# A change to a kernel

A Trainium2 kernel in raw Bass. Each change is traced through the code before it is run; then its result is given, and at the end why.

## The inputs

From the reference program:

~~~python
kernel_name = 'mk_cond_seq_d2_seqx_r4_8fc394'
~~~

The reference program's inputs, by name, type and shape:

~~~text
x: float32 [64, 64, 256]
cond_1024: float32 [64, 256]
mask_BxS_bf0: bool [64, 64]
L0_cond_w_adaln1: float32 [512, 256]
L0_cond_b_adaln1: float32 [512]
L0_cond_w_adaln2: float32 [512, 256]
L0_cond_b_adaln2: float32 [512]
L0_cond_wq: float32 [256, 256]
L0_cond_bq: float32 [256]
L0_cond_wk: float32 [256, 256]
L0_cond_bk: float32 [256]
L0_cond_wv: float32 [256, 256]
L0_cond_bv: float32 [256]
L0_cond_wo: float32 [256, 256]
L0_cond_bo: float32 [256]
L0_cond_w1: float32 [1024, 256]
L0_cond_b1: float32 [1024]
L0_cond_w2: float32 [256, 1024]
L0_cond_b2: float32 [256]
L1_cond_Wc: float32 [256, 1536]
L1_cond_bc: float32 [1536]
L1_cond_Wq: float32 [256, 256]
L1_cond_bq: float32 [256]
L1_cond_Wk: float32 [256, 256]
L1_cond_bk: float32 [256]
L1_cond_Wv: float32 [256, 256]
L1_cond_bv: float32 [256]
L1_cond_Wo: float32 [256, 256]
L1_cond_bo: float32 [256]
L1_cond_W1: float32 [256, 1024]
L1_cond_b1: float32 [1024]
L1_cond_W2: float32 [1024, 256]
L1_cond_b2: float32 [256]
~~~

## The kernel

This version passes the check below. Parts that the changes do not touch are left out, as marked.

~~~python
from contextlib import ExitStack
import numpy as np
import concourse.bass as bass
from concourse import mybir
from concourse.alu_op_type import AluOpType as ALU
ACT = mybir.ActivationFunctionType
AX = mybir.AxisListType
F32 = mybir.dt.float32
F32R = mybir.dt.float32r
U8 = mybir.dt.uint8
P = 128
B, S, H = 64, 64, 256
NH = 16
HD = H // NH
MLP = 1024
EPS = 1e-5
GB = 4
G = GB * S
T = G // P
C = H // P
NG = B // GB
HC = MLP // P
HP = HC // 2
ROUNDS = NG // 2 - 1
HT = 4
RT = 2
PAIR = 2 * (HD + 1)
NPAIR = NH // 2
# ... lines 29 to 37 left out
COLS, NCOLS = {}, 0
# ... lines 39 to 43 left out
class Unit:
    def __init__(self, r, c):
        self.static = isinstance(r, int)
        self.index = 4 * r + c
        self.layer = c % 4 // 2
        self.stream = c % 2
        self.turn = r + c // 4
        self.group = 2 * r + 2 * (c // 4) + c % 2
def build(nc, x, cond_t, mask, pieces, cols, rows, ident_in, out):
    ctx = ExitStack()
    with ctx:
        def sb(name, shape, dt=F32):
            return ctx.enter_context(nc.sbuf_tensor(name, shape, dt))
# ... lines 57 to 63 left out
        wvo = [[sb(f"wvo{l}{h}", [P, C, 2 * H], F32R) for h in ("hi", "lo")] for l in range(2)]
        w1 = [[sb(f"w1{l}{h}", [P, 2, C, MLP // 2], F32R) for h in ("hi", "lo")] for l in range(2)]
        w2 = [[sb(f"w2{l}{h}", [P, HC, H], F32R) for h in ("hi", "lo")] for l in range(2)]
        ring = sb("ring", [P, RING, PIECE])
        ident = sb("ident", [P, P])
        col = sb("col", [P, NCOLS])
        row = sb("row", [P, len(ROWS), H])
        mask8 = sb("mask8", [P, NG * T, S], U8)
# ... lines 72 to 77 stand in the diff
        xres = [sb(f"xres{s}", [P, T, H]) for s in "AB"]
        xout = sb("xout", [P, T, H])
        gate_rows = xout[0:B, :, :]
        part = [sb(f"part{w}", [P, T, H]) for w in range(2)]
        gate = [sb(f"gate{w}", [P, T, H]) for w in range(2)]
# ... lines 83 to 87 left out
        mod = [sb(f"mod{w}", [P, C, G]) for w in range(2)]
        nrm = [[sb(f"nrm{w}{h}", [P, C, G], F32R) for h in ("hi", "lo")] for w in range(2)]
        maskf = sb("maskf", [P, T, S])
        qt = sb("qt", [P, C, G])
        kt = sb("kt", [P, C, G])
        kheads = sb("kheads", [P, C, HT, G])
        vt = sb("vt", [P, T, H])
        vswap = sb("vswap", [P, T, H])
        vpairs = sb("vpairs", [P, GB, NPAIR, PAIR])
        prob = sb("prob", [P, T, RT, C * HT, S])
        top = sb("top", [P, T, RT, C * HT])
        probt = sb("probt", [P, T, RT, 4, P])
        inv = sb("inv", [P, T, NH])
        yn = sb("yn", [P, T, H])
        yt = [sb(f"yt{h}", [P, C, G], F32R) for h in ("hi", "lo")]
        hid = sb("hid", [P, 2, 2, G])
        ht = [sb(f"ht{h}", [P, HC, G], F32R) for h in ("hi", "lo")]
# ... lines 105 to 123 stand in the diff
                eng.wait_ge(s[name], per * (u.index - back) + k)
        def await_group(eng, name, u, back=0, per=1, k=1):
            if not u.static or u.group >= back:
                eng.wait_ge(s[name], per * (u.group - back) + k)
        def await_alone(eng, name, u, back=0, per=1, k=1):
            if not u.static or u.index >= back:
                eng.wait_ge(s[name], per * (u.index - back) + k)
# ... lines 131 to 149 stand in the diff
            return ap.bitcast(F32)
        def split_parts(name):
            kind, l = name[:2], int(name[2])
            if kind == "qk":
                return [w[:, :, :].rearrange("p c n -> p (c n)") for w in wqk[l]]
            if kind == "vo":
                return [w[:, :, :].rearrange("p c n -> p (c n)") for w in wvo[l]]
            part_no = "ab".index(name[3])
# ... lines 158 to 161 left out
        def await_piece(eng, name):
            n = PIECES.index(name)
            eng.wait_ge(s[f"piece_in{n % RING}"], 16 * (n // RING) + 16)
        def staged(name):
            return ring[:, PIECES.index(name) % RING, :]
        def run_slots(eng, slot):
# ... lines 168 to 170 left out
            with eng.Fori(1, ROUNDS) as i:
                for q in range(1, 5):
                    slot(Unit(i, q), Unit(i, q - 1), Unit(i, q + 1))
            for q in range(1, 4):
                slot(Unit(ROUNDS, q), Unit(ROUNDS, q - 1), Unit(ROUNDS, q + 1) if q < 3 else None)
            slot(None, Unit(ROUNDS, 3), None)
        block = ctx.enter_context(nc.Block())
        @block.sync
# ... lines 179 to 186 stand in the diff
                for half in range(2):
                    sp.dma_start(gate[w][64 * half:64 * half + 64, :, :],
                                 gates_g[u.group, w, half].partition_broadcast(64)).then_inc(s[f"gate_in{w}"], 16)
            def load_piece(n):
                if n >= RING:
                    old = PIECES[n - RING]
                    if old in ADAPTIVE:
                        sp.wait_ge(s["ada_mm"], ADAPTIVE.index(old) + 1)
                    else:
                        sp.wait_ge(s["w_hi"], SPLIT.index(old) + 1)
                        sp.wait_ge(s["w_lo"], SPLIT.index(old) + 1)
                sp.dma_start(ring[:, n % RING, :], pieces[n]).then_inc(s[f"piece_in{n % RING}"], 16)
            load_x(Unit(0, 0))
            sp.dma_start(ident[:, :], ident_in).then_inc(s["const_in"], 16)
            sp.dma_start(cond[:, :, :], cond_t.rearrange("(c p) b -> p c b", p=P)).then_inc(s["const_in"], 16)
            sp.dma_start(col[:, :], cols).then_inc(s["const_in"], 16)
            load_piece(0)
            load_piece(1)
            sp.dma_start(row[:, :, :], rows.partition_broadcast(P)).then_inc(s["const_in"], 16)
# ... lines 206 to 212 left out
            sp.wait_ge(s["ada_read"], ADA_READS)
            sp.dma_start(gates_dram.rearrange("w b f -> b w f"), gate_rows[:, :, :]).then_inc(s["gate_out"], 16)
            sp.wait_ge(s["gate_out"], 16)
            def swap_values(u):
                await_unit(sp, "v_done", u)
                await_unit(sp, "vpairs_done", u, back=1, per=4, k=4)
                for half in range(2):
                    sp.dma_start(vswap[64 * half:64 * half + 64, :, :], vt[64 - 64 * half:128 - 64 * half, :, :])\
                      .then_inc(s["v_swapped"], 16)
            def slot(a, m, nx):
                if a is not None:
                    swap_values(a)
                if m is not None and m.layer == 1:
                    load_gate(1, m)
# ... lines 227 to 233 stand in the diff
                    if q in (2, 3):
                        load_x(Unit(i, q + 2))
                    slot(Unit(i, q), Unit(i, q - 1), Unit(i, q + 1))
            slot(Unit(0, 0), None, Unit(0, 1))
            round_(0)
            with sp.Fori(1, ROUNDS) as i:
# ... lines 240 to 243 left out
            sp.wait_ge(s["out_stored"], 16 * NG)
        @block.tensor
        def _(pe):
            def product(o, n_k, lhs, rhs, moving=False, lo_wait=None):
                for k in range(n_k):
                    for weight in range(2):
                        pair = (weight, 0) if moving else (0, weight)
                        pe.matmul(o, lhs(k, pair[0]), rhs(k, pair[1]), start=(k == 0 and weight == 0), stop=False)
                if lo_wait is not None:
                    lo_wait()
# ... lines 254 to 259 stand in the diff
                    for c in range(C):
                        mm = pe.transpose(bk[:, c * G + t * P:c * G + (t + 1) * P],
                                          src[:, t, c * P:(c + 1) * P], ident[:, :])
                return mm
            def turn_norm0(u):
                await_unit(pe, "xn0", u, per=T, k=T)
                turn(xn[0], b_turn).then_inc(s["turned0"], 1)
            def adaptive(name):
                n = ADAPTIVE.index(name)
                await_piece(pe, name)
                if n:
                    pe.wait_ge(s["ada_read"], sum(READS[:n]))
# ... lines 272 to 275 left out
                for j in FEATURE_CHUNKS[name]:
                    for k in range(C):
                        mm = pe.matmul(b_mlp[:, j * B:(j + 1) * B], w[:, k, j * P:(j + 1) * P], cc[:, k, :],
                                       start=(k == 0), stop=(k == C - 1))
                if name in GATE_COLUMNS:
                    a = GATE_COLUMNS[name]
                    for k in range(C):
                        mm = pe.matmul(b_mlp[0:B, 256:512], cc[:, k, :], w[:, k, a:a + H],
                                       start=(k == 0), stop=(k == C - 1))
                mm.then_inc(s["ada_mm"], 1)
            def project(u):
                w, x_ = wqk[u.layer], nrm[0]
                await_unit(pe, "hi0", u)
                for which, name, free in ((1, "k_mm", "pt_dve"), (0, "q_mm", "pt_act")):
                    await_unit(pe, free, u, back=1, per=T, k=1)
                    for c in range(C):
                        a = which * H + c * P
                        mm = product(b_mix[which][:, c * G:(c + 1) * G], C, lambda k, h: w[h][:, k, a:a + P],
                                     lambda k, h: x_[h][:, k, :], moving=True,
                                     lo_wait=lambda: which == 1 and c == 0 and await_unit(pe, "lo0", u))
# ... lines 296 to 321 stand in the diff
            def hidden(u, a):
# ... lines 323 to 358 stand in the diff
                    mm.then_inc(s["pt_mm"], 1)
            def values(u, t):
                for r in range(RT):
                    if t == 0 and r == 0:
                        await_alone(pe, "vpairs_done", u, per=4, k=4)
                    await_alone(pe, ("pt_act", "pt_dve")[r], u, per=T, k=t + 1)
                    for q in range(4):
                        pair = 4 * (q // 2) + 2 * r + q % 2
                        for j in range(2):
                            mm = pe.matmul(b_y[t][64 * j:64 * j + 64, pair * PAIR:(pair + 1) * PAIR],
                                           probt[:, t, r, q, 64 * j:64 * j + 64], vpairs[:, 2 * t + j, pair, :],
                                           start=True, stop=True)
                mm.then_inc(s["pv_mm"], 1)
            def turn_y(u):
                await_unit(pe, "y_done", u, per=T, k=T)
# ... lines 374 to 384 stand in the diff
            def slot(a, m, nx):
                first = m is None
                if a is not None:
# ... lines 388 to 398 stand in the diff
                if first:
                    for name in ADAPTIVE[1:]:
                        adaptive(name)
                if a is not None:
                    turn_probs(a, m, 0)
# ... lines 404 to 416 stand in the diff
            run_slots(pe, slot)
        @block.scalar
        def _(act):
            def split_hi(name):
# ... lines 421 to 427 stand in the diff
                    await_unit(act, "v_mm", u, back=1)
                act.activation(nrm[w][0][:, :, :], mod[w][:, :, :], ACT.Copy).then_inc(s[f"hi{w}"], 1)
            act.wait_ge(s["const_in"], 16 * CONSTS)
            act.activation(silu_cond[:, :, :], cond[:, :, :], ACT.Silu).then_inc(s["silu"], 1)
            for name in PIECES[:EARLY]:
                if name in SPLIT:
                    split_hi(name)
            norm_hi(0, Unit(0, 0))
            def slot(a, m, nx):
                if a is not None:
                    for name, dst in (("k", kt), ("q", qt)):
                        await_unit(act, f"{name}_mm", a)
                        if name == "q":
                            await_unit(act, "score_mm", a, back=1, per=4, k=4)
                        else:
                            await_unit(act, "kheads_done", a, back=1, per=HT, k=HT)
                        for c in range(C):
                            act.activation(dst[:, c, :], b_mix["qk".index(name)][:, c * G:(c + 1) * G], ACT.Identity,
                                           bias=c_(f"b{name}{a.layer}", c)).then_inc(s[f"{name}_done"], 1)
                if m is not None:
                    norm_hi(1, m)
# ... lines 449 to 461 stand in the diff
                    for name in PIECES[EARLY:]:
                        if name in SPLIT:
                            split_hi(name)
                if a is not None:
                    for t in range(T):
                        for r in range(RT):
                            await_unit(act, "shifted", a, per=4, k=2 * t + r + 1)
                            act.activation(prob[:, t, r], prob[:, t, r], ACT.Exp, scale=SCORE_SCALE[a.layer])\
                               .then_inc(s["exp_done"], 1)
                    for t in range(T):
                        await_unit(act, "pt_mm", a, per=4, k=2 * t + 1)
                        await_unit(act, "pv_mm", a, back=1, per=T, k=T)
                        act.activation(probt[:, t, 0], b_pt[t][0][:, :].rearrange("p (q n) -> p q n", q=4), ACT.Copy)\
                           .then_inc(s["pt_act"], 1)
                    await_unit(act, "y_turned", a)
                    await_unit(act, "wo_mm", a, back=1)
# ... lines 478 to 483 stand in the diff
            def split_lo(name):
                dve.wait_ge(s["w_hi"], SPLIT.index(name) + 1)
                hi, lo = split_parts(name)
                dve.tensor_tensor(lo, staged(name), raw(hi), ALU.subtract).then_inc(s["w_lo"], 1)
            def adaptive(name):
                n = ADAPTIVE.index(name)
                dve.wait_ge(s["ada_mm"], n + 1)
                for j, (dst, chunk, plus) in FEATURE_TARGETS(name, scale, shift).items():
                    dve.tensor_scalar(dst[:, chunk, :], b_mlp[:, j * B:(j + 1) * B], c_(name, j), plus,
                                      ALU.add, ALU.add).then_inc(s["ada_read"], 1)
                if name in GATE_COLUMNS:
# ... lines 495 to 503 stand in the diff
                await_unit(dve, f"aggr{w}", u, per=T, k=T)
                dve.tensor_scalar(var_eps[w][:, :], moments[w][:, :, 1], EPS, None, ALU.add).then_inc(s[f"var{w}"], 1)
            def normed(w, u, src):
                await_unit(dve, f"rstd{w}", u)
                await_unit(dve, f"turned{w}", u, back=1)
                for t in range(T):
                    dve.tensor_scalar(xn[w][:, t, :], src[:, t, :], moments[w][:, t, 0:1], rstd[w][:, t:t + 1],
# ... lines 511 to 542 stand in the diff
                else:
                    await_unit(dve, "v_done", u)
                    await_unit(dve, "pv_mm", u, back=1, per=T, k=T)
                for odd in range(2):
                    half = slice(64 * odd, 64 * odd + 64)
# ... lines 548 to 555 stand in the diff
                    await_unit(dve, "score_mm", u, per=4, k=k)
                    await_unit(dve, "pt_mm", u, back=1, per=4, k=4)
                    if u.layer == 0:
                        dve.tensor_tensor(dst, src, maskf[:, t, :].unsqueeze(1).broadcast_to([P, C * HT, S]),
                                          ALU.add).then_inc(s["masked"], 1)
                        await_group(dve, "masked", u, per=4, k=k)
                        src = dst
                    dve.tensor_reduce(top[:, t, r, :], src, AX.X, ALU.max).then_inc(s["topped"], 1)
                    await_unit(dve, "topped", u, per=4, k=k)
                    dve.tensor_tensor(dst, src, top[:, t, r, :].unsqueeze(2).broadcast_to([P, C * HT, S]),
                                      ALU.subtract).then_inc(s["shifted"], 1)
            dve.memset(vpairs[:, :, :, :], 0.0).then_inc(s["dve_ready"], 1)
            dve.wait_ge(s["dve_ready"], 1)
            dve.memset(vpairs[0:64, :, :, HD:HD + 1], 1.0).then_inc(s["dve_ready"], 1)
            dve.memset(vpairs[64:128, :, :, PAIR - 1:PAIR], 1.0).then_inc(s["dve_ready"], 1)
# ... lines 571 to 584 stand in the diff
                    await_unit(dve, "score_mm", a, back=1, per=4, k=4)
# ... lines 586 to 611 stand in the diff
                            split_lo(name)
# ... lines 613 to 713 stand in the diff
ADA_READS = sum(READS)
CONSTS = 6
def FEATURE_TARGETS(name, scale, shift):
    one, none = (scale, 1.0), (shift, 0.0)
    parts = {"ada1": {0: (one, 0, 0), 2: (none, 0, 0)}, "ada2": {0: (one, 0, 1), 2: (none, 0, 1)},
             "c0": {0: (none, 1, 0), 2: (one, 1, 0)}, "c1": {2: (none, 1, 1)}, "c2": {0: (one, 1, 1)}}[name]
    return {j + c: (kind[0][l][w], c, kind[1]) for j, (kind, l, w) in parts.items() for c in range(C)}
# ... lines 721 to 759 left out
~~~

## The check

Each version is built for the chip and then run in the instruction-level simulator with its race detector on. The run must end, and the outputs must be finite and agree with the reference within bounds. A version can fail by a data race, a semaphore race, a deadlock, NaN or inf, wrong values, a read of memory that it has not written, or a refusal by the build. The simulator fills memory that was never written with NaN and refuses most reads of bytes that still belong to an earlier tile.

## Change 1, to the kernel above

~~~diff
--- before.py
+++ after.py
@@ -72,6 +72,7 @@
         cond = sb("cond", [P, C, B])
         silu_cond = sb("silu_cond", [P, C, B])
         minus_half = sb("minus_half", [P, T])
+        table_probe = sb("table_probe", [P, 1])
         scale = [[sb(f"scale{l}{w}", [P, C, B]) for w in range(2)] for l in range(2)]
         shift = [[sb(f"shift{l}{w}", [P, C, B]) for w in range(2)] for l in range(2)]
         xin = [sb(f"xin{s}", [P, T, H]) for s in "AB"]
@@ -105,19 +106,21 @@
         b_turn = bank("b_turn")
         b_mix = [bank("b_mix0"), bank("b_mix1")]
         b_score = [[bank(f"b_score{t}{r}") for r in range(RT)] for t in range(T)]
+        b_hid = b_mix + [b_turn, b_mix[0]]
         b_y = [b_score[t][0] for t in range(T)]
         b_wo = b_score[0][1]
         b_yt = b_score[1][1]
+        b_v = b_score[1][1]
         b_pt = [b_mix, [b_score[1][1], b_score[0][1]]]
         b_mlp = bank("b_mlp")
         names = """const_in xin_A xin_B gate_in0 gate_in1 gate_out out_stored piece_in0 piece_in1 piece_in2
             w_hi w_lo ada_mm ada_read pool_ready dve_ready silu
-            stat0 aggr0 var0 rstd0 xn0 turned0 scaled0 mod0 hi0 lo0
-            stat1 aggr1 var1 rstd1 xn1 turned1 scaled1 mod1 hi1 lo1
+            stat0 aggr0 var0 rstd0 xn0 turned0 mod0 hi0 lo0
+            stat1 aggr1 var1 rstd1 xn1 turned1 mod1 hi1 lo1 gelu_table
             q_mm k_mm v_mm q_done k_done kheads_done v_done v_swapped vpairs_done score_mm mask_ready masked topped shifted exp_done
             pt_mm pt_act pt_dve pv_mm inv_done y_done y_turned y_hi y_lo wo_mm
-            w1_mm h_f32 h_hi h_lo w2_mm
-            base0 sum0 gated0 res0 base1 sum1 gated1 res1""".split()
+            w1_mm h_f32 h_hi h_lo_pool h_lo_dve w2_mm
+            gate_bias0 base0 gated0 res0 gate_bias1 base1 gated1 res1""".split()
         s = {n: ctx.enter_context(nc.semaphore(f"s_{n}")) for n in names}
         def await_unit(eng, name, u, back=0, per=1, k=1):
             if not u.static or u.index >= back:
@@ -131,19 +134,12 @@
                 eng.nop(nofuse=True)
         def await_x(eng, u):
             eng.wait_ge(s["xin_" + "AB"[u.stream]], 16 * u.turn + 16)
-        def await_residual(eng, w, u):
-            if u.layer == 0:
-                await_unit(eng, f"sum{w}", u)
-            else:
-                await_group(eng, f"res{w}", u)
         def c_(name, j):
             return col[:, COLS[name][0] + j:COLS[name][0] + j + 1]
         def row_all(name):
             return row[:, ROWS.index(name), :].unsqueeze(1).broadcast_to([P, T, H])
-        def tokens(m, u):
-            return m[:, :, bass.ds(u.group * GB, GB)].unsqueeze(3).broadcast_to([P, C, GB, S])
-        def by_seq(ap):
-            return ap.rearrange("p c (b s) -> p c b s", b=GB)
+        def of_seq(m, u, c, b):
+            return m[:, c, bass.ds(u.group * GB + b, 1)]
         def by_chunk(bk):
             return bk[:, :].rearrange("p (c n) -> p c n", c=2)
         def raw(ap):
@@ -179,8 +175,8 @@
         def _(sp):
             def load_x(u):
                 if not u.static or u.turn >= 1:
-                    sp.wait_ge(s["xn0"], T * (u.index - 4) + T)
-                    sp.wait_ge(s["base0"], u.group - 2 + 1)
+                    await_alone(sp, "xn0", u, back=4, per=T, k=T)
+                    await_alone(sp, "base0", u, back=4)
                 sp.dma_start(xin[u.stream][:, :, :], x_g[u.group]).then_inc(s["xin_" + "AB"[u.stream]], 16)
             def load_gate(w, u):
                 await_group(sp, f"gated{w}", u, back=1)
@@ -227,7 +223,7 @@
                 if a is not None and a.layer == 1:
                     load_gate(0, a)
                 if m is not None and m.layer == 1:
-                    await_group(sp, "res1", m)
+                    await_alone(sp, "res1", m)
                     sp.dma_start(out_g[m.group], xout[:, :, :]).then_inc(s["out_stored"], 16)
             def round_(i):
                 for q in range(1, 5):
@@ -254,6 +250,19 @@
                 for k in range(n_k):
                     mm = pe.matmul(o, lhs(k, 0 if moving else 1), rhs(k, 1 if moving else 0), start=False,
                                    stop=(k == n_k - 1))
+                return mm
+            def out_products(bk, n_k, x_, w, cols_, hi_wait, lo_wait):
+                for t in range(T):
+                    for k in range(n_k):
+                        hi_wait(t, k)
+                        for weight in range(2):
+                            pe.matmul(bk[:, t * H:(t + 1) * H], x_[0][:, k, t * P:(t + 1) * P], w[weight][:, k, cols_],
+                                      start=(t == 0 and k == 0 and weight == 0), stop=False)
+                lo_wait()
+                for t in range(T):
+                    for k in range(n_k):
+                        mm = pe.matmul(bk[:, t * H:(t + 1) * H], x_[1][:, k, t * P:(t + 1) * P], w[0][:, k, cols_],
+                                       start=False, stop=(t == T - 1 and k == n_k - 1))
                 return mm
             def turn(src, bk):
                 for t in range(T):
@@ -296,26 +305,28 @@
                     mm.then_inc(s[name], 1)
                 if u.static and u.index == 0:
                     pe.wait_ge(s["w_lo"], SPLIT.index("vo0") + 1)
-                await_unit(pe, "q_done", u, per=C, k=C)
+                await_unit(pe, "y_lo", u, back=1)
                 for t in range(T):
-                    mm = product(b_mix[0][:, t * H:(t + 1) * H], C, lambda k, h: x_[h][:, k, t * P:(t + 1) * P],
+                    mm = product(b_v[:, t * H:(t + 1) * H], C, lambda k, h: x_[h][:, k, t * P:(t + 1) * P],
                                  lambda k, h: wvo[u.layer][h][:, k, 0:H])
                 mm.then_inc(s["v_mm"], 1)
-            def scores(u, t):
-                for r in range(RT):
-                    if t == 0 and r == 0:
-                        await_alone(pe, "kheads_done", u, per=HT, k=HT)
-                    if r == 0:
-                        await_alone(pe, "y_done", u, back=1, per=T, k=t + 1)
-                    else:
-                        await_alone(pe, ("sum0", "y_lo")[t], u, back=1)
-                    rows_ = slice(64 * r, 64 * r + 64)
-                    for c in range(C):
-                        for j in range(2):
-                            b = slice((2 * t + j) * S, (2 * t + j + 1) * S)
-                            mm = pe.matmul(b_score[t][r][64 * j:64 * j + 64, c * HT * S:(c + 1) * HT * S],
-                                           qt[rows_, c, b], kheads[rows_, c, :, b], start=True, stop=True)
-                    mm.then_inc(s["score_mm"], 1)
+            def scores(u, t, r):
+                if t == 0 and r == 0:
+                    await_alone(pe, "kheads_done", u, per=HT, k=HT)
+                    await_alone(pe, "q_done", u, per=C, k=C)
+                if r == 0:
+                    await_alone(pe, "y_done", u, back=1, per=T, k=t + 1)
+                elif t == 0:
+                    await_alone(pe, "res0", u, back=1)
+                else:
+                    await_alone(pe, "v_done", u)
+                rows_ = slice(64 * r, 64 * r + 64)
+                for c in range(C):
+                    for j in range(2):
+                        b = slice((2 * t + j) * S, (2 * t + j + 1) * S)
+                        mm = pe.matmul(b_score[t][r][64 * j:64 * j + 64, c * HT * S:(c + 1) * HT * S],
+                                       qt[rows_, c, b], kheads[rows_, c, :, b], start=True, stop=True)
+                mm.then_inc(s["score_mm"], 1)
             def turn_norm1(u):
                 await_unit(pe, "xn1", u, per=T, k=T)
                 turn(xn[1], b_turn).then_inc(s["turned1"], 1)
@@ -323,36 +334,37 @@
                 w = w1[u.layer]
                 await_unit(pe, "hi1", u)
                 for jp in range(HP):
-                    if jp >= 2:
-                        await_unit(pe, "h_hi", u, per=HC, k=2 * (jp - 1))
+                    if jp == 3:
+                        await_unit(pe, "h_hi", u, per=HC, k=2)
+                    elif jp == 2:
+                        await_unit(pe, "mod1", u, per=C * GB, k=C * GB)
                     elif a is not None:
-                        await_unit(pe, ("v_done", "k_done")[jp], a, per=(1, C)[jp], k=(1, C)[jp])
+                        await_unit(pe, ("q_done", "k_done")[jp], a, per=C, k=C)
                     else:
                         await_unit(pe, ("pt_act", "pt_dve")[jp], u, per=T, k=1)
                     for e in range(2):
                         j = 2 * jp + e
                         hc = slice(j % 4 * P, j % 4 * P + P)
-                        mm = product(b_mix[jp % 2][:, e * G:(e + 1) * G],
+                        mm = product(b_hid[jp][:, e * G:(e + 1) * G],
                                      C, lambda k, h: w[h][:, j // 4, k, hc], lambda k, h: nrm[1][h][:, k, :],
                                      moving=True, lo_wait=lambda: j == 0 and await_unit(pe, "lo1", u))
                     mm.then_inc(s["w1_mm"], 1)
             def mlp_out(u):
-                await_unit(pe, "sum1", u, back=1)
-                def hidden_hi(k, h):
-                    if t == 0 and h == 0 and k % 2 == 0:
+                await_unit(pe, "res1", u, back=1)
+                def hidden_hi(t, k):
+                    if t == 0 and k % 2 == 0:
                         await_unit(pe, "h_hi", u, per=HC, k=k + 2)
-                    return ht[h][:, k, t * P:(t + 1) * P]
-                for t in range(T):
-                    mm = product(b_mlp[:, t * H:(t + 1) * H], HC, hidden_hi, lambda k, h: w2[u.layer][h][:, k, :],
-                                 lo_wait=lambda: t == 0 and await_unit(pe, "h_lo", u, per=HP, k=HP))
-                mm.then_inc(s["w2_mm"], 1)
+                def hidden_lo():
+                    await_unit(pe, "h_lo_pool", u, per=HP // 2, k=HP // 2)
+                    await_unit(pe, "h_lo_dve", u, per=HP // 2, k=HP // 2)
+                out_products(b_mlp, HC, ht, w2[u.layer], slice(0, H), hidden_hi, hidden_lo).then_inc(s["w2_mm"], 1)
             def turn_probs(u, m, t):
                 for r in range(RT):
                     await_unit(pe, "exp_done", u, per=4, k=r + 1 if t == 0 else 4)
                     if t == 0 and m is not None:
-                        await_unit(pe, "h_hi", m, per=HC, k=2 * (2 + r + 1))
+                        await_unit(pe, "h_hi", m, per=HC, k=(8, 4)[r])
                     elif t == 0:
-                        await_unit(pe, ("v_done", "k_done")[r], u, per=(1, C)[r], k=(1, C)[r])
+                        await_unit(pe, ("q_done", "k_done")[r], u, per=C, k=C)
                     for q in range(4):
                         mm = pe.transpose(b_pt[t][r][:, q * P:(q + 1) * P],
                                           prob[:, t, r, 2 * q:2 * q + 2, :].rearrange("p h k -> p (h k)"), ident[:, :])
@@ -374,11 +386,8 @@
                 turn(yn, b_yt).then_inc(s["y_turned"], 1)
             def attention_out(u):
                 await_unit(pe, "y_hi", u)
-                for t in range(T):
-                    mm = product(b_wo[:, t * H:(t + 1) * H], C, lambda k, h: yt[h][:, k, t * P:(t + 1) * P],
-                                 lambda k, h: wvo[u.layer][h][:, k, H:2 * H],
-                                 lo_wait=lambda: t == 0 and await_unit(pe, "y_lo", u))
-                mm.then_inc(s["wo_mm"], 1)
+                out_products(b_wo, C, yt, wvo[u.layer], slice(H, 2 * H), lambda t, k: None,
+                             lambda: await_unit(pe, "y_lo", u)).then_inc(s["wo_mm"], 1)
             pe.wait_ge(s["const_in"], 16 * CONSTS)
             turn_norm0(Unit(0, 0))
             adaptive("ada1")
@@ -388,11 +397,13 @@
                     if first:
                         pe.wait_ge(s["w_lo"], SPLIT.index("qk0") + 1)
                     project(a)
+                    scores(a, 0, 0)
                 if m is not None:
                     turn_norm1(m)
                 if a is not None:
-                    scores(a, 0)
-                    scores(a, 1)
+                    scores(a, 0, 1)
+                    scores(a, 1, 0)
+                    scores(a, 1, 1)
                 if m is not None:
                     hidden(m, a)
                     mlp_out(m)
@@ -404,13 +415,13 @@
                     turn_probs(a, m, 1)
                     values(a, 0)
                     values(a, 1)
-                    turn_y(a)
                     if nx is not None:
                         if m is None:
-                            await_unit(pe, "scaled0", a)
+                            await_unit(pe, "mod0", a, per=C * GB, k=C * GB)
                         else:
-                            await_unit(pe, "scaled1", m)
+                            await_unit(pe, "h_hi", m, per=HC, k=6)
                         turn_norm0(nx)
+                    turn_y(a)
                     attention_out(a)
                 if first:
                     pe.wait_ge(s["w_lo"], len(SPLIT))
@@ -421,7 +432,7 @@
                 await_piece(act, name)
                 act.activation(split_parts(name)[0], staged(name), ACT.Copy).then_inc(s["w_hi"], 1)
             def norm_hi(w, u):
-                await_unit(act, f"mod{w}", u)
+                await_unit(act, f"mod{w}", u, per=C * GB, k=C * GB)
                 if w == 1:
                     await_unit(act, "w1_mm", u, back=1, per=HP, k=HP)
                 else:
@@ -449,13 +460,14 @@
                     await_unit(act, "w2_mm", m, back=1)
                     for jp in range(HP):
                         await_unit(act, "w1_mm", m, per=HP, k=jp + 1)
+                        taken = ("h_lo_pool", "h_lo_dve")[jp % 2]
                         if jp >= 2:
-                            await_unit(act, "h_lo", m, per=HP, k=jp - 1)
+                            await_unit(act, taken, m, per=HP // 2, k=1)
                         else:
-                            await_unit(act, "h_lo", m, back=1, per=HP, k=HP)
+                            await_unit(act, taken, m, back=1, per=HP // 2, k=HP // 2)
                         for e in range(2):
                             j = 2 * jp + e
-                            src, bias = b_mix[jp % 2][:, e * G:(e + 1) * G], c_(f"b1{m.layer}", j)
+                            src, bias = b_hid[jp][:, e * G:(e + 1) * G], c_(f"b1{m.layer}", j)
                             act.activation(hid[:, jp % 2, e, :], src, ACT.Gelu, bias=bias).then_inc(s["h_f32"], 1)
                             act.activation(ht[0][:, j, :], src, ACT.Gelu, bias=bias).then_inc(s["h_hi"], 1)
                 else:
@@ -478,6 +490,8 @@
                     act.activation(yt[0][:, :, :], by_chunk(b_yt), ACT.Copy).then_inc(s["y_hi"], 1)
                     if nx is not None:
                         norm_hi(0, nx)
+                    await_unit(act, "gelu_table", a, back=1)
+                    act.activation(table_probe[:, :], col[:, 0:1], ACT.Gelu).then_inc(s["gelu_table"], 1)
             run_slots(act, slot)
         @block.vector
         def _(dve):
@@ -495,9 +509,10 @@
                     w = 0 if name == "c1" else 1
                     dve.tensor_tensor(gate_rows[:, w, :], b_mlp[0:B, 256:512], row[0:B, ROWS.index(f"bg{w}"), :],
                                       ALU.add).then_inc(s["ada_read"], 1)
-            def moments_of(w, u, src):
+            def stats_of(w, u, src):
                 for t in range(T):
                     dve.bn_stats(stats[w][:, t, :], src[:, t, :]).then_inc(s[f"stat{w}"], 1)
+            def variance_of(w, u):
                 await_alone(dve, f"stat{w}", u, per=T, k=T)
                 for t in range(T):
                     dve.bn_aggr(moments[w][:, t, :], stats[w][:, t, :]).then_inc(s[f"aggr{w}"], 1)
@@ -511,32 +526,35 @@
                                       ALU.subtract, ALU.mult).then_inc(s[f"xn{w}"], 1)
             def source(u):
                 return xin[u.stream] if u.layer == 0 else xres[u.stream]
-            def times_scale(w, u):
+            def modulate(w, u):
                 await_unit(dve, f"turned{w}", u)
                 await_unit(dve, f"lo{w}", u, back=1)
-                dve.tensor_tensor(by_seq(mod[w][:, :, :]), by_seq(by_chunk(b_turn)), tokens(scale[u.layer][w], u),
-                                  ALU.mult).then_inc(s[f"scaled{w}"], 1)
+                for c in range(C):
+                    for b in range(GB):
+                        at = slice(b * S, (b + 1) * S)
+                        dve.tensor_scalar(mod[w][:, c, at], by_chunk(b_turn)[:, c, at], of_seq(scale[u.layer][w], u, c, b),
+                                          of_seq(shift[u.layer][w], u, c, b), ALU.mult, ALU.add)\
+                           .then_inc(s[f"mod{w}"], 1)
             def norm_lo(w, u):
                 await_unit(dve, f"hi{w}", u)
                 dve.tensor_tensor(nrm[w][1][:, :, :], mod[w][:, :, :], raw(nrm[w][0][:, :, :]), ALU.subtract)\
                    .then_inc(s[f"lo{w}"], 1)
-            def take_product(w, u, bk, bias):
+            def residual(w, u, bk):
                 await_unit(dve, ("wo_mm", "w2_mm")[w], u)
-                if u.layer == 0:
-                    await_group(dve, f"base{w}", u)
-                    dve.tensor_tensor(xres[u.stream][:, :, :], by_chunk(bk), part[w][:, :, :], ALU.add)\
-                       .then_inc(s[f"sum{w}"], 1)
-                    return
-                dve.tensor_tensor(part[w][:, :, :], by_chunk(bk), row_all(bias), ALU.add).then_inc(s[f"sum{w}"], 1)
-            def add_gated(w, u):
-                if u.layer == 0:
-                    return
-                await_group(dve, f"gated{w}", u)
-                if w == 1 and not (u.static and u.group == 0):
-                    dve.wait_ge(s["out_stored"], 16 * u.group)
-                dst = xres[u.stream] if w == 0 else xout
-                dve.tensor_tensor(dst[:, :, :], xres[u.stream][:, :, :], part[w][:, :, :], ALU.add)\
-                   .then_inc(s[f"res{w}"], 1)
+                last = w == 1 and u.layer == 1
+                dst = (xout if last else xres[u.stream])[:, :, :]
+                product = by_chunk(bk)
+                if u.layer == 1:
+                    dve.wait_ge(s[f"gate_in{w}"], 32 * u.group + 32)
+                    if last and not (u.static and u.group == 0):
+                        dve.wait_ge(s["out_stored"], 16 * u.group)
+                    await_unit(dve, f"base{w}", u)
+                    dve.tensor_tensor(dst, product, gate[w][:, :, :], ALU.mult).then_inc(s[f"gated{w}"], 1)
+                    await_group(dve, f"gated{w}", u)
+                    product = dst
+                else:
+                    await_unit(dve, f"base{w}", u)
+                dve.tensor_tensor(dst, product, part[w][:, :, :], ALU.add).then_inc(s[f"res{w}"], 1)
             def pair_values(u, swapped):
                 if swapped:
                     await_unit(dve, "v_swapped", u, per=32, k=32)
@@ -548,8 +566,8 @@
                     src = (vt, vswap)[swapped][half, :, :].rearrange("p t (n o d) -> p t n o d", n=NPAIR, o=2)
                     dve.tensor_copy(vpairs[half, odd ^ swapped:GB:2, :, odd * (HD + 1):odd * (HD + 1) + HD],
                                     src[:, :, :, odd, :]).then_inc(s["vpairs_done"], 1)
-            def softmax(u, t):
-                for r in range(RT):
+            def softmax(u, t, rs=range(RT)):
+                for r in rs:
                     k = 2 * t + r + 1
                     src = b_score[t][r][:, :].rearrange("p (h k) -> p h k", h=C * HT)
                     dst = prob[:, t, r]
@@ -571,14 +589,21 @@
             dve.wait_ge(s["dve_ready"], 3)
             dve.wait_ge(s["const_in"], 16 * CONSTS)
             await_x(dve, Unit(0, 0))
-            moments_of(0, Unit(0, 0), xin[0])
+            stats_of(0, Unit(0, 0), xin[0])
+            variance_of(0, Unit(0, 0))
             normed(0, Unit(0, 0), xin[0])
             adaptive("ada1")
             dve.wait_ge(s["ada_read"], READS[0])
-            times_scale(0, Unit(0, 0))
+            modulate(0, Unit(0, 0))
             split_lo("qk0")
             split_lo("vo0")
             norm_lo(0, Unit(0, 0))
+            def lo_of_hidden(jp, u):
+                await_unit(dve, "h_hi", u, per=HC, k=2 * jp + 2)
+                if jp == 1:
+                    await_unit(dve, "w2_mm", u, back=1)
+                dve.tensor_tensor(ht[1][:, 2 * jp:2 * jp + 2, :], hid[:, jp % 2], raw(ht[0][:, 2 * jp:2 * jp + 2, :]),
+                                  ALU.subtract).then_inc(s["h_lo_dve"], 1)
             def slot(a, m, nx):
                 if a is not None:
                     await_unit(dve, "k_done", a, per=C, k=C)
@@ -586,26 +611,36 @@
                     for j in range(HT):
                         dve.tensor_scalar(kheads[:, :, j, :], kt[:, :, :], c_("head", j), None, ALU.mult)\
                            .then_inc(s["kheads_done"], 1)
+                if m is not None:
+                    normed(1, m, xres[m.stream])
+                if a is not None:
                     await_unit(dve, "v_mm", a)
                     await_unit(dve, "vpairs_done", a, back=1, per=4, k=4)
-                    dve.tensor_tensor(vt[:, :, :], by_chunk(b_mix[0]), row_all(f"bv{a.layer}"), ALU.add)\
+                    dve.tensor_tensor(vt[:, :, :], by_chunk(b_v), row_all(f"bv{a.layer}"), ALU.add)\
                        .then_inc(s["v_done"], 1)
+                if m is not None:
+                    modulate(1, m)
+                if a is not None:
                     pair_values(a, 0)
-                if m is not None:
-                    times_scale(1, m)
-                if a is not None:
                     if a.layer == 0:
                         await_group(dve, "masked", a, back=1, per=4, k=4)
                         dve.tensor_scalar(maskf[:, :, :], mask8[:, bass.ds(a.group * T, T), :], -BIG, BIG,
                                           ALU.mult, ALU.mult).then_inc(s["mask_ready"], 1)
                         await_group(dve, "mask_ready", a)
+                if m is not None:
+                    norm_lo(1, m)
+                if a is not None:
                     softmax(a, 0)
-                if m is not None:
-                    norm_lo(1, m)
-                if a is not None:
-                    softmax(a, 1)
-                if m is not None:
-                    take_product(1, m, b_mlp, f"b2{m.layer}")
+                    softmax(a, 1, [0])
+                if m is not None:
+                    lo_of_hidden(1, m)
+                if a is not None:
+                    softmax(a, 1, [1])
+                    if m is not None:
+                        pair_values(a, 1)
+                if m is not None:
+                    lo_of_hidden(3, m)
+                    residual(1, m, b_mlp)
                 else:
                     for name in PIECES[3:]:
                         if name in SPLIT:
@@ -613,101 +648,89 @@
                         else:
                             adaptive(name)
                     dve.wait_ge(s["ada_read"], ADA_READS)
-                if a is not None:
                     pair_values(a, 1)
-                    for t in range(T):
-                        await_unit(dve, "pt_mm", a, per=4, k=2 * t + 2)
-                        await_unit(dve, "pv_mm", a, back=1, per=T, k=T)
-                        dve.tensor_copy(probt[:, t, 1], b_pt[t][1][:, :].rearrange("p (q n) -> p q n", q=4))\
-                           .then_inc(s["pt_dve"], 1)
-                if m is not None:
-                    add_gated(1, m)
+                def take_probs(t):
+                    await_unit(dve, "pt_mm", a, per=4, k=2 * t + 2)
+                    await_unit(dve, "pv_mm", a, back=1, per=T, k=T)
+                    dve.tensor_copy(probt[:, t, 1], b_pt[t][1][:, :].rearrange("p (q n) -> p q n", q=4))\
+                       .then_inc(s["pt_dve"], 1)
+                def take_y(t):
+                    sums = b_y[t][:, 0:NPAIR * PAIR].rearrange("p (h n) -> p h n", h=NH)
+                    await_unit(dve, "pv_mm", a, per=T, k=t + 1)
+                    dve.reciprocal(inv[:, t, :], sums[:, :, HD]).then_inc(s["inv_done"], 1)
+                    await_unit(dve, "inv_done", a, per=T, k=t + 1)
+                    await_unit(dve, "y_turned", a, back=1)
+                    dve.tensor_tensor(yn[:, t, :].rearrange("p (h d) -> p h d", h=NH), sums[:, :, 0:HD],
+                                      inv[:, t, :].unsqueeze(2).broadcast_to([P, NH, HD]), ALU.mult)\
+                       .then_inc(s["y_done"], 1)
+                if a is None:
+                    return
+                take_probs(0)
                 if nx is not None:
                     if nx.layer == 0:
                         await_x(dve, nx)
                     else:
-                        await_residual(dve, 1, m)
-                    moments_of(0, nx, source(nx))
-                if a is not None:
-                    for t in range(T):
-                        sums = b_y[t][:, 0:NPAIR * PAIR].rearrange("p (h n) -> p h n", h=NH)
-                        await_unit(dve, "pv_mm", a, per=T, k=t + 1)
-                        dve.reciprocal(inv[:, t, :], sums[:, :, HD]).then_inc(s["inv_done"], 1)
-                        await_unit(dve, "inv_done", a, per=T, k=t + 1)
-                        await_unit(dve, "y_turned", a, back=1)
-                        dve.tensor_tensor(yn[:, t, :].rearrange("p (h d) -> p h d", h=NH), sums[:, :, 0:HD],
-                                          inv[:, t, :].unsqueeze(2).broadcast_to([P, NH, HD]), ALU.mult)\
-                           .then_inc(s["y_done"], 1)
-                        if t == 0 and nx is not None:
-                            normed(0, nx, source(nx))
-                    if nx is not None:
-                        times_scale(0, nx)
-                    await_unit(dve, "y_hi", a)
-                    dve.tensor_tensor(yt[1][:, :, :], by_chunk(b_yt), raw(yt[0][:, :, :]), ALU.subtract)\
-                       .then_inc(s["y_lo"], 1)
-                    if nx is not None:
-                        norm_lo(0, nx)
-                    take_product(0, a, b_wo, f"bo{a.layer}")
-                    add_gated(0, a)
-                    await_residual(dve, 0, a)
-                    moments_of(1, a, xres[a.stream])
-                    normed(1, a, xres[a.stream])
+                        await_unit(dve, "res1", m)
+                    stats_of(0, nx, source(nx))
+                take_probs(1)
+                if nx is not None:
+                    variance_of(0, nx)
+                take_y(0)
+                if nx is not None:
+                    normed(0, nx, source(nx))
+                take_y(1)
+                if nx is not None:
+                    modulate(0, nx)
+                await_unit(dve, "y_hi", a)
+                dve.tensor_tensor(yt[1][:, :, :], by_chunk(b_yt), raw(yt[0][:, :, :]), ALU.subtract)\
+                   .then_inc(s["y_lo"], 1)
+                if nx is not None:
+                    norm_lo(0, nx)
+                residual(0, a, b_wo)
+                await_unit(dve, "res0", a)
+                stats_of(1, a, xres[a.stream])
+                variance_of(1, a)
             run_slots(dve, slot)
         @block.gpsimd
         def _(pool):
             def inverse_root(w, u):
                 await_unit(pool, f"var{w}", u)
                 pool.tensor_tensor(rstd[w][:, :], var_eps[w][:, :], minus_half[:, :], ALU.pow).then_inc(s[f"rstd{w}"], 1)
-            def plus_shift(w, u):
-                await_unit(pool, f"scaled{w}", u)
-                pool.tensor_tensor(by_seq(mod[w][:, :, :]), by_seq(mod[w][:, :, :]), tokens(shift[u.layer][w], u),
-                                   ALU.add).then_inc(s[f"mod{w}"], 1)
-            def base(w, u, src, bias):
-                pool.tensor_tensor(part[w][:, :, :], src[:, :, :], row_all(bias), ALU.add).then_inc(s[f"base{w}"], 1)
-            def gated(w, u):
-                await_unit(pool, f"sum{w}", u)
-                pool.wait_ge(s[f"gate_in{w}"], 32 * u.group + 32)
-                pool.tensor_tensor(part[w][:, :, :], part[w][:, :, :], gate[w][:, :, :], ALU.mult)\
-                    .then_inc(s[f"gated{w}"], 1)
+            def base(w, u, src):
+                await_unit(pool, f"res{w}", u, back=1)
+                bias = row_all(ROW_OF[w] + str(u.layer))
+                if u.layer == 1:
+                    pool.wait_ge(s[f"gate_in{w}"], 32 * u.group + 32)
+                    pool.tensor_tensor(part[w][:, :, :], gate[w][:, :, :], bias, ALU.mult).then_inc(s[f"gate_bias{w}"], 1)
+                    await_group(pool, f"gate_bias{w}", u)
+                    bias = part[w][:, :, :]
+                pool.tensor_tensor(part[w][:, :, :], src[:, :, :], bias, ALU.add).then_inc(s[f"base{w}"], 1)
             pool.memset(minus_half[:, :], -0.5).then_inc(s["pool_ready"], 1)
             pool.wait_ge(s["pool_ready"], 1)
             inverse_root(0, Unit(0, 0))
             pool.wait_ge(s["const_in"], 16 * CONSTS)
-            pool.wait_ge(s["ada_read"], READS[0])
-            plus_shift(0, Unit(0, 0))
             def slot(a, m, nx):
-                if a is not None and a.layer == 0:
-                    await_x(pool, a)
-                    if m is not None:
-                        await_residual(pool, 0, m)
-                    base(0, a, xin[a.stream], "bo0")
-                if m is not None:
-                    if m.layer == 0:
-                        await_unit(pool, "sum0", m)
-                        if m.stream == 1:
-                            await_unit(pool, "sum1", m, back=1)
-                        elif not m.static or m.group > 0:
-                            pool.wait_ge(s["res1"], m.group)
-                        base(1, m, xres[m.stream], "b20")
-                    plus_shift(1, m)
-                    for jp in range(HP):
+                if m is not None:
+                    inverse_root(1, m)
+                if a is not None:
+                    if a.layer == 0:
+                        await_x(pool, a)
+                    else:
+                        await_unit(pool, "res1", a, back=2)
+                    base(0, a, xin[a.stream] if a.layer == 0 else xres[a.stream])
+                if m is not None:
+                    await_unit(pool, "res0", m)
+                    base(1, m, xres[m.stream])
+                    for jp in (0, 2):
                         await_unit(pool, "h_hi", m, per=HC, k=2 * jp + 2)
                         if jp == 0:
                             await_unit(pool, "w2_mm", m, back=1)
                         pool.tensor_tensor(ht[1][:, 2 * jp:2 * jp + 2, :], hid[:, jp % 2], raw(ht[0][:, 2 * jp:2 * jp + 2, :]),
-                                           ALU.subtract).then_inc(s["h_lo"], 1)
-                    if m.layer == 1:
-                        gated(1, m)
+                                           ALU.subtract).then_inc(s["h_lo_pool"], 1)
                 if nx is not None:
                     inverse_root(0, nx)
-                    if m is None:
-                        pool.wait_ge(s["ada_read"], ADA_READS)
-                    plus_shift(0, nx)
-                if a is not None:
-                    if a.layer == 1:
-                        gated(0, a)
-                    inverse_root(1, a)
             run_slots(pool, slot)
+ROW_OF = ("bo", "b2")
 FEATURE_CHUNKS = {"ada1": range(4), "ada2": range(4), "c0": range(4), "c1": (2, 3), "c2": (0, 1)}
 GATE_COLUMNS = {"c1": 0, "c2": H}
 READS = [len(FEATURE_CHUNKS[n]) + (n in GATE_COLUMNS) for n in ADAPTIVE]
~~~

### Trace

1. The diff, hunk by hunk.
 - `table_probe` [P,1] is added.
 - `b_hid` maps hidden chunks to b_mix0, b_mix1, b_turn, b_mix0. `b_v` becomes `b_score[1][1]`.
 - Semaphores: `scaled*`, `sum*`, `h_lo` go; `gelu_table`, `h_lo_pool`, `h_lo_dve`, `gate_bias*` arrive (five out, five in).
 - `of_seq` gives a [P,1] scalar; `await_residual` goes.
 - SP: `load_x` counts units of `xn0` and `base0`; the store waits `res1` per unit.
 - PE: `out_products`, V into `b_v`, scores per (t,r), new waits in `hidden`, `mlp_out` and `turn_probs`, and `turn_norm0(nx)` ahead of `turn_y`.
 - ACT: modulation count 8, split `h_lo` waits, Gelu probe.
 - DVE: `modulate`, `residual`, `lo_of_hidden`, split moments, reordered slot.
 - Pool: `base` for both layers, `jp` 0 and 2 only, shift work gone.

2. `out_products`: does one start flag serve two column halves? At t=0,k=0,weight=0 start clears the bank's bits. The t=1 columns 256..511 then find clear bits and overwrite, later products add, and the lo phase adds to both halves. The Trainium skill's PSUM page gives exactly this idiom for groups on disjoint columns. The terms are x_hi·w_hi, x_hi·w_lo, x_lo·w_hi, as before.

3. Bank `b_score[1][1]`, in order: V, scores(1,1), probabilities t=1 r=0, y transpose.
 - V waits `y_lo` back=1; `y_lo` itself waits `y_hi`, so both old readers are done.
 - scores(1,1) waits `v_done`. `turn_probs` t=1 waits `exp_done` 4, behind `shifted` 4.
 - `turn_y` follows `y_done` 2, which follows `pv_mm` 2, which needs `pt_act` 2.
 
 No overlap remains. `b_score[0][1]` is reused by scores(0,1) after `res0` back=1; `res0` is the last step of the residual that reads `b_wo`.

4. `b_turn` as hidden bank for jp=2: `hidden` waits `mod1` at 8 per unit, meaning all eight `modulate` reads are over. ACT reads chunks 4 and 5, raising `h_hi` to 6, and `turn_norm0(nx)` waits `h_hi` 6. In the first slot it waits `mod0` 8. `turn_norm1(m)` comes after `project(a)`, which waits `hi0`, hence `mod0`. In the last slot the PE has already waited `h_hi` 8 of the previous m through `turn_probs`.

5. b_mix: jp=0 waits `q_done`, jp=1 `k_done`, jp=3 waits `h_hi` 2, when chunk pair 0 has left b_mix0. `turn_probs` t=0 waits 8 for b_mix0 and 4 for b_mix1, matching jp=3 and jp=1. `project` waits `pt_dve` and `pt_act` back=1.

6. `hid` and `ht`: jp 0,2 use hid slot 0 and Pool; jp 1,3 use slot 1 and DVE. For jp≥2 ACT waits count 1 of its taker; for jp<2 the previous unit's 2. Each taker waits `w2_mm` back=1 before its first low write, and `mlp_out` waits 2 from both. Each semaphore has one incrementing engine.

7. Could the reordering make a cycle? A middle slot by hand:
 - PE `project`, then scores(0,0), needing `kheads_done` (DVE's first work) and `q_done` (ACT before `norm_hi(1,m)`).
 - DVE `normed(1,m)` needs `rstd1`, Pool's first work, from `var1` of the previous slot. `turn_norm1` follows.
 - DVE V copy needs `v_mm`, already issued; `modulate(1,m)` needs `turned1`. ACT then raises `hi1`, and DVE `norm_lo` follows.
 - The remaining scores precede `hidden`. Softmax rows 1 to 3 need only scores; `lo_of_hidden(1)` needs `h_hi` 4; ACT jp=3 then proceeds, and `lo_of_hidden(3)` needs 8. `pair_values(a,1)` needs the swap, which SP issues after `v_done`.
 - `turn_norm0(nx)` needs `xn0`, issued after `take_y(0)` only; `take_y(1)` and `turn_y` follow; `modulate(0,nx)` precedes the `y_hi` wait, and the PE has already passed `turn_norm0`.
 
 Every wait points backward.

8. First slot: Pool no longer waits `ada_read`; the scale and shift tables are now read by DVE, after `READS[0]` initially and `ADA_READS` later. `pair_values(a,1)` stands in the else branch, so it runs once either way. ACT's weight splitting depends on loads freed by PE adaptive work and DVE `w_lo`, neither needing exp. Last slot: a is None, DVE returns after `residual`, and Pool's nx branch is skipped.

9. `residual`, layer 1, w=0: does writing xres destroy the base? `part0` already holds x + gate·bias, and DVE waits `base0` before `dst = product*gate`. It then waits `gated0` before adding. Pool's next `part0` write waits `res0` back=1. Base for layer 1 reads xres after `res1` back=2, the same stream's layer 0 unit. base(1,m) waits `res0` of m, and the next xres write follows DVE's `base1` wait. Algebraically (y+bias)·gate+x is kept.

10. xout aliases `gate_rows`. At group 0 the `out_stored` wait is skipped, but `gate_in1` 32 is waited first, and SP loads gates only after `gate_out` 16. Later groups wait 16·group. Gate reload waits `gated` of the previous group; Pool's gate read precedes `base`, which precedes `gated`.

11. `load_x` for index 4: `xn0` ≥ 2 and `base0` ≥ 1, the readers of index 0. `base0` now rises once per unit, so per-unit counting agrees. `gate_bias` and `gated` rise only in layer 1, and group counting fits them.

12. Operand legality: `modulate` takes 64 columns of PSUM and two fp32 [P,1] SBUF scalars, at the same start partition, as the skill's VectorE page permits. In the loop the scalars have a register offset; the printed lines show no rule against it, and the replaced code already used `bass.ds` on the same tables as tensor operands. `table_probe` adds 4 bytes, reads the loaded `col`, and each rewrite waits the previous `gelu_table`. Pool operands are all SBUF.

13. DVE self-dependences: `stats_of(1,a)` waits `res0`; `stats_of(0,nx)` waits `res1` of m, the same stream; `variance_of` waits `stat` and `aggr`; the low part waits `hi`, which waits all eight `mod`. `var_eps` is overwritten only after `rstd` was awaited.

14. The riskiest new access is hidden chunk 2 in `b_turn`; the `mod1` wait and `h_hi` k=6 close it. The register-addressed scalar leaves a small doubt at build time. No fault was found, so the forecast is a pass.

Verdict before the run: it passes the check (chance of passing: 86 in 100).

### Result

The version passed the check.

## Why change 1 passed

A near version deadlocked:

~~~text
DeadlockException: Deadlock detected!
simulate(): machine quiescent with 31 timeline(s) still parked — deadlock:
  core 0 I-3763: parked on SemWait { wait: SyncWait { sync_type: semaphore, id: 108, ant_name: Some("s_piece_in1"), wait_mode: sem_ge_imm, wait_value: Some(48), wait_reg: None }, receive_overhead_ns: 8 }
  core 0 I-399: parked on SemWait { wait: SyncWait { sync_type: semaphore, id: 109, ant_name: Some("s_piece_in2"), wait_mode: sem_ge_imm, wait_value: Some(48), wait_reg: None }, receive_overhead_ns: 12 }
[cut]
~~~

From that version to this one:

~~~diff
--- before.py
+++ after.py
@@ -176,6 +176,6 @@
             def load_x(u):
                 if not u.static or u.turn >= 1:
-                    sp.wait_ge(s["xn0"], T * (u.index - 4) + T)
-                    sp.wait_ge(s["base0"], u.index - 4 + 1)
+                    await_alone(sp, "xn0", u, back=4, per=T, k=T)
+                    await_alone(sp, "base0", u, back=4)
                 sp.dma_start(xin[u.stream][:, :, :], x_g[u.group]).then_inc(s["xin_" + "AB"[u.stream]], 16)
             def load_gate(w, u):
@@ -224,5 +224,5 @@
                     load_gate(0, a)
                 if m is not None and m.layer == 1:
-                    await_unit(sp, "res1", m)
+                    await_alone(sp, "res1", m)
                     sp.dma_start(out_g[m.group], xout[:, :, :]).then_inc(s["out_stored"], 16)
             def round_(i):
@@ -258,10 +258,10 @@
                         for weight in range(2):
                             pe.matmul(bk[:, t * H:(t + 1) * H], x_[0][:, k, t * P:(t + 1) * P], w[weight][:, k, cols_],
-                                      start=(k == 0 and weight == 0), stop=False)
+                                      start=(t == 0 and k == 0 and weight == 0), stop=False)
                 lo_wait()
                 for t in range(T):
                     for k in range(n_k):
                         mm = pe.matmul(bk[:, t * H:(t + 1) * H], x_[1][:, k, t * P:(t + 1) * P], w[0][:, k, cols_],
-                                       start=False, stop=(k == n_k - 1))
+                                       start=False, stop=(t == T - 1 and k == n_k - 1))
                 return mm
             def turn(src, bk):
@@ -637,5 +637,6 @@
                 if a is not None:
                     softmax(a, 1, [1])
-                    pair_values(a, 1)
+                    if m is not None:
+                        pair_values(a, 1)
                 if m is not None:
                     lo_of_hidden(3, m)
@@ -648,4 +649,5 @@
                             adaptive(name)
                     dve.wait_ge(s["ada_read"], ADA_READS)
+                    pair_values(a, 1)
                 def take_probs(t):
                     await_unit(dve, "pt_mm", a, per=4, k=2 * t + 2)
~~~

The easiest place to break is the first slot, where `m` is None. On DVE, `pair_values(a, 1)` waits for `v_swapped`. SP raises that only in `swap_values`, and it enters its first slot only after `sp.wait_ge(s["ada_read"], ADA_READS)` and the `gate_out` wait. DVE itself raises `ada_read`, in `adaptive(name)` over `PIECES[3:]`.

In this version the else branch runs that loop, then `dve.wait_ge(s["ada_read"], ADA_READS)`, and only then `pair_values(a, 1)`. The earlier call, after `softmax(a, 1, [1])`, is guarded by `if m is not None`.

The near version made the early call unguarded. DVE then waits for a swap that SP cannot start before DVE's own later reads. The loads of later pieces then stop: `load_piece` waits for `ada_mm` or for `w_hi` and `w_lo` of the piece that held the slot, and later adaptive products wait for `ada_read`. Two instructions are therefore parked on `s_piece_in1` and `s_piece_in2` at 48, the third load into each slot; which engines they belong to is likely PE and ACT, since the message names none and is cut. The rule comes from the code: in-order engine programs with a circular wait. The pass settles nothing about the chip.

The trace in hindsight. The forecast was right. The decisive place is step 8, which says of `pair_values(a,1)` that it "stands in the else branch, so it runs once either way". It counts the calls but not the order: it does not join the `v_swapped` wait to SP's earlier `ADA_READS` wait. Step 7's cycle check ran a middle slot, where SP's setup is over, so the deadlock risk of the first slot was closed only in part. Step 2 soundly closed the start flag that spans two column halves. Step 12 rested on no printed rule about register-offset scalars; the run settles that the build accepts them. SP's remaining piece loads stand in left-out lines.

To carry over. When a change moves work earlier on one engine, trace the first slot separately: check that nothing moved ahead of set-up work waits for another engine that is itself waiting for that set-up work.
